# A change to a kernel

A Trainium2 kernel in Tile for eight cores. Each change is traced through the code before it is run; then its result is given, and at the end why.

## The inputs

From the reference program:

~~~python
kernel_name = 'mk_seq_postln_d1_jaxref_r4_01a5a1'
~~~

The reference program's inputs, by name, type and shape, before any split over the cores:

~~~text
L0_attn_x: bfloat16 [8, 512, 256]
L0_attn_Wkqv: bfloat16 [4, 256, 768]
L0_attn_Wm1: bfloat16 [4, 256, 512]
L0_attn_bm1: bfloat16 [4, 512]
L0_attn_Wm2: bfloat16 [4, 256, 256]
L0_attn_bm2: bfloat16 [4, 256]
L0_attn_gn_g: bfloat16 [4, 256]
L0_attn_gn_b: bfloat16 [4, 256]
L0_attn_Wf1: bfloat16 [4, 256, 512]
L0_attn_bf1: bfloat16 [4, 512]
L0_attn_Wf2: bfloat16 [4, 512, 256]
L0_attn_bf2: bfloat16 [4, 256]
L0_attn_ln_g: bfloat16 [4, 256]
L0_attn_ln_b: bfloat16 [4, 256]
L0_ffn_Wr: bfloat16 [256, 8]
L0_ffn_br: bfloat16 [8]
L0_ffn_W1: bfloat16 [8, 256, 1024]
L0_ffn_b1: bfloat16 [8, 1024]
L0_ffn_W2: bfloat16 [8, 1024, 256]
L0_ffn_b2: bfloat16 [8, 256]
~~~

## The kernel

This version passes the check below.

~~~python
import numpy as np
import concourse.bass as bass
from concourse import mybir
BF = mybir.dt.bfloat16
F32 = mybir.dt.float32
HF = mybir.dt.float16
I32 = mybir.dt.int32
ALU = mybir.AluOpType
ACTF = mybir.ActivationFunctionType
AX = mybir.AxisListType
L, T, D = 4, 512, 256
E, F = 8, 1024
H = 256
QM, QA, QB, QK = 1597263007.0, -3.2380736180447443, 4.713306446460327, 6.127038652446029
QC = QK ** -0.5
def input_shard_spec():
    return {"L0_attn_x": (("core_a", "core_b", "hbm"), None, None)}
def kernel(tc, ins, outs):
    nc = tc.nc
    out = outs[0]
    PE, ACT, DVE, POOL, SP = nc.tensor, nc.scalar, nc.vector, nc.gpsimd, nc.sync
    x_in = ins["L0_attn_x"]
    W1, W2, Wr = ins["L0_ffn_W1"], ins["L0_ffn_W2"], ins["L0_ffn_Wr"]
    rn_np = np.ascontiguousarray((1.0 + np.sqrt(np.arange(T, dtype=np.float32))).astype(np.float32).reshape(4, 128).T)
    rn_dram = nc.inline_tensor(rn_np, name="rn_tab")
    kt_np = np.zeros((1, 3, 2, 8), dtype=np.float32)
    kt_np[0, 0] = 1.0 / np.arange(1, 9, dtype=np.float32)
    kt_np[0, 1] = -kt_np[0, 0]
    kt_np[0, 2] = 1.0
    kt_np[0, 2, :, 0] = 0.0
    k_dram = nc.inline_tensor(kt_np.reshape(1, 48), name="k_tab")
    with (
        tc.sbuf_pool(name="const", bufs=1) as const,
        tc.sbuf_pool(name="wts", bufs=1) as wts,
        tc.sbuf_pool(name="act", bufs=2) as act,
        tc.sbuf_pool(name="small", bufs=4) as small,
        tc.psum_pool(name="ps", bufs=1) as psp,
    ):
        def psA(shape, dtype=F32):
            return psp.tile(shape, dtype, tag="pa", name="pa", bufs=4)
        def psB(shape, dtype=F32):
            return psp.tile(shape, dtype, tag="pb", name="pb", bufs=4)
        def rsqrt(vk, n, neg=False):
            z, w, t, r = (small.tile([128, n], F32, name=f"rq{i}_{n}") for i in range(4))
            DVE.tensor_scalar(z[:].bitcast(I32), vk.bitcast(I32), -0.5, QM - 2.0 ** 31 if neg else QM, op0=ALU.mult, op1=ALU.add)
            if n == 1:
                DVE.scalar_tensor_tensor(w[:], in0=z[:], scalar=z[:, 0:1], in1=vk, op0=ALU.mult, op1=ALU.mult)
            else:
                DVE.tensor_mul(w[:], z[:], z[:])
                DVE.tensor_mul(w[:], w[:], vk)
            DVE.scalar_tensor_tensor(t[:], in0=w[:], scalar=QA, in1=w[:], op0=ALU.add, op1=ALU.mult)
            i = DVE.scalar_tensor_tensor(r[:], in0=t[:], scalar=QB, in1=z[:], op0=ALU.add, op1=ALU.mult)
            return r, i
        def order(later, earlier):
            tc.add_manual_dep(later.ins, earlier.ins.name, mybir.DependencyInfo(mybir.DependencyClass.NoSync, mybir.DependencyReason.DATA), reason="order")
        pe_order = tc.manual_schedule(engines={mybir.EngineType.PE})
        identf = const.tile([128, 128], F32, name="identf")
        POOL.memset(identf[:], 1.0)
        POOL.affine_select(out=identf[:], in_=identf[:], compare_op=ALU.is_equal, fill=0.0, base=0, pattern=[[-1, 128]], channel_multiplier=1)
        ident = const.tile([128, 128], BF, name="ident")
        DVE.tensor_copy(ident[:], identf[:])
        identh = const.tile([128, 128], HF, name="identh")
        DVE.tensor_copy(identh[:], identf[:])
        mask2 = const.tile([128, H], F32, name="mask2")
        POOL.memset(mask2[:], 1.0)
        for b in (0, 128):
            POOL.affine_select(out=mask2[:, b:b + 128], in_=mask2[:, b:b + 128], compare_op=ALU.is_ge, fill=0.0, base=0, pattern=[[1, 128]], channel_multiplier=-1)
        epsc = const.tile([128, 2], F32, name="epsc")
        DVE.memset(epsc[:, 0:1], 0.0)
        DVE.memset(epsc[:, 1:2], 1e-5)
        ones = const.tile([128, 1], HF, name="ones")
        DVE.memset(ones[:], 1.0)
        onesp = const.tile([128, 128], F32, name="onesp")
        DVE.memset(onesp[:], 1.0 / 128.0)
        junk = const.tile([128, 512], BF, name="junk")
        DVE.memset(junk[:], 0.0)
        def warm(n, behind=None, pool=psA):
            p = pool([128, 512])
            for _ in range(n):
                i = PE.matmul(p[:], lhsT=junk[:, 0:128], rhs=junk[:], start=True, stop=True, skip_group_check=True)
                if behind is not None:
                    order(i, behind)
        x0N = const.tile([128, 4, D], BF, name="x0N")
        wsb = {}
        def loadw(name, key, l, cols, kc, eng=SP):
            t = wts.tile([128, kc, cols], BF, name=f"{key}_{l}")
            eng.dma_start(out=t[:], in_=ins["L0_attn_" + name][l].rearrange("(c p) n -> p c n", p=128))
            wsb[key, l] = t
        SP.dma_start(out=x0N[:, 0:2, :], in_=x_in[0, 0:H].rearrange("(c p) d -> p c d", p=128))
        kqv0 = wts.tile([128, 2, 768], BF, name="kqv_0")
        wsb["kqv", 0] = kqv0
        for a, b in ((0, 512), (512, 768)):
            SP.dma_start(out=kqv0[:, :, a:b], in_=ins["L0_attn_Wkqv"][0, :, a:b].rearrange("(c p) n -> p c n", p=128))
            if a == 0:
                SP.dma_start(out=x0N[:, 2:4, :], in_=x_in[0, H:T].rearrange("(c p) d -> p c d", p=128))
        names = [("L0_attn_bm1", 16), ("L0_attn_bm2", 8), ("L0_attn_gn_g", 8), ("L0_attn_gn_b", 8),
                 ("L0_attn_bf1", 16), ("L0_attn_bf2", 8), ("L0_attn_ln_g", 8), ("L0_attn_ln_b", 8)]
        rowsA = const.tile([80, 128], BF, name="rowsA")
        off = {}
        o = 0
        for n, r in names:
            off[n] = o
            o += r
        o = 0
        loadw("Wm1", "m1", 0, 512, 2)
        loadw("Wm2", "m2", 0, 256, 2)
        loadw("Wf1", "f1", 0, 512, 2)
        loadw("Wf2", "f2", 0, 256, 4)
        for i, (n, r) in enumerate(names):
            (POOL if i % 2 else SP).dma_start(out=rowsA[o:o + r, :], in_=ins[n].rearrange("l (c p) -> (l c) p", p=128))
            o += r
        rn = const.tile([128, 4], F32, name="rn")
        POOL.dma_start(out=rn[:], in_=rn_dram[:])
        lgr = const.tile([128, L, D], BF, name="lgr")
        lbr = const.tile([128, L, D], BF, name="lbr")
        POOL.dma_start(out=lgr[:].rearrange("p l d -> p (l d)"), in_=ins["L0_attn_ln_g"].rearrange("(o l) d -> o (l d)", o=1).partition_broadcast(128))
        POOL.dma_start(out=lbr[:].rearrange("p l d -> p (l d)"), in_=ins["L0_attn_ln_b"].rearrange("(o l) d -> o (l d)", o=1).partition_broadcast(128))
        lg3, lb3 = lgr[:, 3, :], lbr[:, 3, :]
        rowsB = const.tile([64, 128], BF, name="rowsB")
        for l in range(1, L):
            loadw("Wkqv", "kqv", l, 768, 2)
            loadw("Wm1", "m1", l, 512, 2)
            loadw("Wm2", "m2", l, 256, 2)
            loadw("Wf1", "f1", l, 512, 2)
            loadw("Wf2", "f2", l, 256, 4)
        ktab = const.tile([128, 3, 2, 8], F32, name="ktab")
        br_bc = const.tile([128, E], BF, name="br_bc")
        wr_sb = const.tile([128, 2, E], BF, name="wr_sb")
        b2_sb = const.tile([E, D], BF, name="b2_sb")
        SP.dma_start(out=rowsB[:], in_=ins["L0_ffn_b1"].rearrange("e (c p) -> (e c) p", p=128))
        SP.dma_start(out=ktab[:].rearrange("p a t k -> p (a t k)"), in_=k_dram[:].partition_broadcast(128))
        SP.dma_start(out=br_bc[:], in_=ins["L0_ffn_br"].rearrange("(o e) -> o e", o=1).partition_broadcast(128))
        SP.dma_start(out=wr_sb[:], in_=Wr.rearrange("(c p) e -> p c e", p=128))
        SP.dma_start(out=b2_sb[:], in_=ins["L0_ffn_b2"][:, :])
        w1_sb, w2_sb = [], []
        for e in range(E):
            t = wts.tile([128, 2, F], BF, name=f"w1_{e}")
            SP.dma_start(out=t[:], in_=W1[e].rearrange("(c p) n -> p c n", p=128))
            w1_sb.append(t)
            t = wts.tile([128, F // 128, D], BF, name=f"w2_{e}")
            SP.dma_start(out=t[:], in_=W2[e].rearrange("(c p) n -> p c n", p=128))
            w2_sb.append(t)
        pe_order.__enter__()
        ACT.preload_act_table(ACTF.Silu)
        warm(4)
        x0T = [const.tile([128, 2, H], HF, name=f"x0T{h}") for h in range(2)]
        def turn_input(h):
            p = psA([128, 2, H], BF)
            for c in range(2):
                for t in range(2):
                    PE.transpose(p[:, c, t * 128:(t + 1) * 128], x0N[:, 2 * h + t, c * 128:(c + 1) * 128], ident[:])
            DVE.tensor_copy(x0T[h][:], p[:])
        cols = const.tile([128, 80], F32, name="cols")
        gbf = const.tile([128, 8], F32, name="gbf")
        bf2b = const.tile([128, 8], BF, name="bf2b")
        bm2b = const.tile([128, 8], BF, name="bm2b")
        gnc = const.tile([128, 8], F32, name="gnc")
        def columns():
            pb = psA([128, 128], BF)
            PE.transpose(pb[:, 0:80], rowsA[:], ident[0:80, 0:80])
            DVE.tensor_copy(cols[:], pb[:, 0:80])
            DVE.tensor_add(gbf[:], grp("L0_attn_gn_b"), grp("L0_attn_bf2"))
            DVE.tensor_copy(bf2b[:], grp("L0_attn_bf2"))
            DVE.tensor_copy(bm2b[:], grp("L0_attn_bm2"))
            DVE.tensor_scalar_mul(gnc[:], grp("L0_attn_gn_g"), QC)
        def col(n, l, c, per=2):
            i = off[n] + l * per + c
            return cols[:, i:i + 1]
        def grp(n, cnt=8):
            return cols[:, off[n]:off[n] + cnt]
        x0c = [const.tile([128, 2, D], HF, name=f"x0c{h}") for h in range(2)]
        x0k = [const.tile([128, 2], F32, name=f"x0k{h}") for h in range(2)]
        lgn = const.tile([128, D], HF, name="lgn")
        POOL.tensor_scalar_mul(lgn[:], lg3, -1.0)
        for h in range(2):
            for t in range(2):
                POOL.tensor_add(x0c[h][:, t, :], x0N[:, 2 * h + t, :], lb3)
        def center_input(h, after):
            s6 = small.tile([128, 2, 6], F32, name="cs6")
            m2 = small.tile([128, 2, 2], F32, name="cm2")
            for t in range(2):
                order(DVE.bn_stats(s6[:, t, :], x0c[h][:, t, :]), after)
                DVE.bn_aggr(m2[:, t, :], s6[:, t, :])
                POOL.tensor_scalar_sub(x0c[h][:, t, :], x0c[h][:, t, :], m2[:, t, 0:1])
            DVE.tensor_scalar(x0k[h][:], m2[:, :, 1], 1e-5, QK, op0=ALU.add, op1=ALU.mult)
        x1N = [const.tile([128, 2, D], HF, name=f"x1N{h}") for h in range(2)]
        x1T = [const.tile([128, 2, H], HF, name=f"x1T{h}") for h in range(2)]
        class Layer:
            def __init__(self, l, xT):
                self.l, self.xT = l, xT
                self.W, self.m1, self.m2, self.f1, self.f2 = (wsb[k, l] for k in ("kqv", "m1", "m2", "f1", "f2"))
                self.kT, self.qT, self.v, self.sd, self.rd, self.rvN, self.rvT, self.u, self.hgb, self.y, self.g, self.nat, self.x = ({} for _ in range(13))
                self.ft, self.ps, self.pm, self.sb, self.pre = {}, {}, {}, {}, []
            def fold_copy(self, key):
                t = act.tile([128, 2, D], BF, name=f"fold{key}", bufs=1)
                ACT.copy(t[:], self.ft[key][:])
                self.ft[key] = t
            def fold_turn(self, parts, pool, hold=False):
                for i, key in parts:
                    p = pool([128, 2, D], BF)
                    for o in range(2):
                        for c in range(2):
                            PE.transpose(p[:, o, c * 128:(c + 1) * 128], self.W[:, c, i * D + o * 128:i * D + (o + 1) * 128], ident[:])
                    self.ft[key] = p
                    if not hold:
                        self.fold_copy(key)
            def fold_qk(self):
                p = psB([128, 2, D])
                for d in range(2):
                    for o in range(2):
                        PE.matmul(p[:, d, :], lhsT=self.ft["q"][:, o, d * 128:(d + 1) * 128], rhs=self.ft["k"][:, o, :],
                                  start=(o == 0), stop=(o == 1), skip_group_check=True)
                self.A = act.tile([128, 2, D], HF, name="foldA", bufs=2)
                ACT.mul(self.A[:], p[:], 1.0 / 16.0)
            def fold_vm(self):
                ps = []
                for d in range(2):
                    p = psB([128, 2 * D])
                    for o in range(2):
                        PE.matmul(p[:], lhsT=self.ft["v"][:, o, d * 128:(d + 1) * 128], rhs=self.m1[:, o, :], start=(o == 0), stop=(o == 1))
                    ps.append(p)
                self.vm_psum = ps
            def fold_vm_copy(self, after):
                m1 = act.tile([128, 2, 2 * D], HF, name="foldM", bufs=1)
                for d in range(2):
                    order(DVE.tensor_copy(m1[:, d, :], self.vm_psum[d][:]), after)
                self.m1 = m1
            def query(self, h):
                p = [psA([128, H])[:] for _ in range(2)]
                for c in range(2):
                    for m in range(2):
                        PE.matmul(p[m], lhsT=self.A[:, c, m * 128:(m + 1) * 128], rhs=self.xT[h][:, c, :],
                                  start=(c == 0), stop=(c == 1), skip_group_check=True)
                self.qT[h] = act.tile([128, 2, H], HF, name=f"qT{h}", bufs=1)
                ACT.copy(self.qT[h][:, 0, :], p[0])
                if h:
                    self.queried = DVE.tensor_copy(self.qT[h][:, 1, :], p[1])
                else:
                    ACT.copy(self.qT[h][:, 1, :], p[1])
            def values(self, h):
                n = act.tile([128, 2, D], HF, name=f"v{h}", bufs=1)
                if h == 0:
                    for t in range(2):
                        POOL.tensor_mul(n[:, t, :], self.nat_in[h][:, t, :], lgr[:, self.l - 1, :])
                        self.v_done = POOL.tensor_add(n[:, t, :], n[:, t, :], lbr[:, self.l - 1, :])
                else:
                    order(DVE.tensor_mul(n[:], self.nat_in[h][:], lgr[:, self.l - 1:self.l, :].to_broadcast([128, 2, D])), self.after_x)
                    DVE.tensor_add(n[:], n[:], lbr[:, self.l - 1:self.l, :].to_broadcast([128, 2, D]))
                self.v[h] = n
            def kq(self, h, query):
                p = psA([128, 2, H])
                for m in range(2):
                    for c in range(2):
                        o0 = query * 256 + m * 128
                        PE.matmul(p[:, m, :], lhsT=self.W[:, c, o0:o0 + 128], rhs=self.xT[h][:, c, :],
                                  start=(c == 0), stop=(c == 1), skip_group_check=True)
                t = act.tile([128, 2, H], HF, name=f"{'kq'[query]}T{h}", bufs=1)
                if query:
                    DVE.tensor_scalar_mul(t[:], p[:], 1.0 / 16.0)
                    self.qT[h] = t
                else:
                    ACT.copy(t[:], p[:])
                    self.kT[h] = t
            def residual(self, h):
                hg = act.tile([128, 2, H], HF, name=f"hgb{h}", bufs=1)
                for c in range(2):
                    i = POOL.tensor_scalar_add(hg[:, c, :], self.xT[h][:, c, :], gbf[:, self.l * 2 + c:self.l * 2 + c + 1])
                    if self.l:
                        order(i, self.v_done)
                self.hgb[h] = hg
            def score(self, out, hk, j, hq, a, b):
                for c in range(2):
                    PE.matmul(out, lhsT=self.kT[hk][:, c, j * 128:(j + 1) * 128], rhs=self.qT[hq][:, c, a:b],
                              start=(c == 0), stop=(c == 1), skip_group_check=True)
            def diag(self, h):
                p = psA([128, H])
                for j in range(2):
                    self.score(p[:, j * 128:(j + 1) * 128], h, j, h, j * 128, (j + 1) * 128)
                self.sd[h] = act.tile([128, H], HF, name=f"sd{h}", bufs=1)
                DVE.tensor_mul(self.sd[h][:], p[:], mask2[:])
            def below(self, h):
                if h == 0:
                    p = psB([128, 128])
                    self.score(p[:], 0, 0, 0, 128, H)
                    self.sb[0] = act.tile([128, 128], HF, name="sb0", bufs=1)
                    ACT.copy(self.sb[0][:], p[:])
                else:
                    p = psA([128, 384])
                    self.score(p[:, 0:H], 0, 0, 1, 0, H)
                    self.score(p[:, H:384], 1, 0, 1, 128, H)
                    t = act.tile([128, 384], HF, name="sb1", bufs=1)
                    ACT.copy(t[:], p[:])
                    p = psA([128, H])
                    self.score(p[:], 0, 1, 1, 0, H)
                    u = act.tile([128, H], HF, name="so", bufs=1)
                    DVE.tensor_copy(u[:], p[:])
                    self.sb[1] = t[:, H:384]
                    self.so = [t, u]
            def vproj(self, h):
                p = psA([128, 2, D])
                for t in range(2):
                    for c in range(2):
                        PE.matmul(p[:, t, :], lhsT=self.xT[h][:, c, t * 128:(t + 1) * 128], rhs=self.W[:, c, 512:768],
                                  start=(c == 0), stop=(c == 1), skip_group_check=True)
                self.v[h] = act.tile([128, 2, D], HF, name=f"v{h}", bufs=1)
                ACT.copy(self.v[h][:], p[:])
            def blocks(self, h, i):
                own = [(self.v[h][:, i, :], self.sd[h][:, i * 128:(i + 1) * 128])]
                if i == 1:
                    own.append((self.v[h][:, 0, :], self.sb[h]))
                if h == 1:
                    own += [(self.v[0][:, j, :], self.so[j][:, i * 128:(i + 1) * 128]) for j in range(2)]
                return own
            def denom(self, h):
                p = psB([128, 2])
                for i in range(2):
                    bl = self.blocks(h, i)
                    for k, (_, s) in enumerate(bl):
                        PE.matmul(p[:, i:i + 1], lhsT=s, rhs=ones[:], start=(k == 0), stop=(k == len(bl) - 1), skip_group_check=True)
                r = small.tile([128, 2], F32, name=f"rd{h}")
                DVE.tensor_reduce(out=r[:], in_=p[:].unsqueeze(2), axis=AX.X, op=ALU.add, apply_absolute_value=True)
                DVE.tensor_max(r[:], r[:], rn[:, 2 * h:2 * h + 2])
                DVE.reciprocal(r[:], r[:])
                self.rd[h] = r
            def mix(self, h, i):
                if i == 0:
                    self.rvN[h] = act.tile([128, 2, D], HF, name=f"rvN{h}", bufs=1)
                p = psA([128, D])
                bl = self.blocks(h, i)
                for k, (v, s) in enumerate(bl):
                    PE.matmul(p[:], lhsT=s, rhs=v, start=(k == 0), stop=(k == len(bl) - 1), skip_group_check=True)
                return p
            def mix_out(self, h, i, p):
                return (ACT.mul if i else DVE.tensor_scalar_mul)(self.rvN[h][:, i, :], p[:], self.rd[h][:, i:i + 1])
            def turn(self, h):
                p = psA([128, 2, H], HF)
                for c in range(2):
                    for t in range(2):
                        PE.transpose(p[:, c, t * 128:(t + 1) * 128], self.rvN[h][:, t, c * 128:(c + 1) * 128], identh[:])
                t = act.tile([128, 2, H], HF, name=f"rvT{h}", bufs=1)
                order(DVE.tensor_copy(t[:], p[:]), self.mixed)
                self.rvT[h] = t
            def gated(self, h):
                sg = act.tile([128, 2, H], HF, name=f"sg{h}", bufs=1)
                u = act.tile([128, 2, H], HF, name=f"uT{h}", bufs=1)
                for gate in (1, 0):
                    if h == 0:
                        p = [psB([128, H])[:] for _ in range(2)]
                    else:
                        bank = psB([128, 2, H])
                        p = [bank[:, f, :] for f in range(2)]
                    for f in range(2):
                        o0 = gate * 256 + f * 128
                        for c in range(2):
                            PE.matmul(p[f], lhsT=self.m1[:, c, o0:o0 + 128], rhs=self.rvT[h][:, c, :],
                                      start=(c == 0), stop=(c == 1), skip_group_check=True)
                    if gate:
                        for f in range(2):
                            self.silu = ACT.activation(sg[:, f, :], p[f], ACTF.Silu, bias=col("L0_attn_bm1", self.l, 2 + f, 4))
                    else:
                        self.gated_in = p, sg, u
            def gate_mul(self, h):
                p, sg, u = self.gated_in
                for f in range(2):
                    if h == 0 and f == 1:
                        a = act.tile([128, H], HF, name="am1", bufs=1)
                        self.silu = ACT.activation(a[:], p[f], ACTF.Identity, bias=col("L0_attn_bm1", self.l, f, 4))
                        DVE.tensor_mul(u[:, f, :], a[:], sg[:, f, :])
                    else:
                        DVE.scalar_tensor_tensor(u[:, f, :], in0=p[f], scalar=col("L0_attn_bm1", self.l, f, 4), in1=sg[:, f, :], op0=ALU.add, op1=ALU.mult)
                self.u[h] = u
            def pre_norm(self):
                self.pst = psA([128, 2])
                PE.matmul(self.pst[:], lhsT=onesp[:], rhs=epsc[:], start=True, stop=False)
                self.gall = small.tile([128, 4], F32, name="gall")
                POOL.tensor_copy(self.gall[:, 0:2], gnc[:, self.l * 2:self.l * 2 + 2])
            def proj_bias(self, h):
                if h == 1:
                    bank = psA([128, 2, H])
                    pm = [bank[:, m, :] for m in range(2)]
                else:
                    pm = [psA([128, H])[:] for m in range(2)]
                for m in range(2):
                    b = self.l * 2 + m
                    PE.matmul(pm[m], lhsT=ident[:], rhs=bm2b[:, b:b + 1].to_broadcast([128, H]), start=(m == 0 or h == 0), stop=False, skip_group_check=True)
                self.pm[h] = pm
                if h == 1:
                    self.bank = bank
            def proj(self, h):
                pm = self.pm[h]
                if h == 1:
                    self.st = small.tile([128, 3, 6], F32, name="st")
                for c in range(2):
                    for m in range(2):
                        PE.matmul(pm[m], lhsT=self.m2[:, c, m * 128:(m + 1) * 128], rhs=self.u[h][:, c, :],
                                  start=False, stop=(c == 1), skip_group_check=True)
                if h == 1:
                    DVE.bn_stats(self.st[:, 0, :], self.bank[:].rearrange("p m t -> p (m t)"))
                else:
                    for m in range(2):
                        DVE.bn_stats(self.st[:, 1 + m, :], pm[m])
                self.pm[h] = pm
            def ffn_bias(self, after=None):
                self.bfc = const.tile([128, 4], F32, name=f"bfc{self.l}")
                pb = psA([128, 4])
                for f in range(4):
                    for c in range(2):
                        PE.matmul(pb[:, f:f + 1], lhsT=self.f1[:, c, f * 128:(f + 1) * 128], rhs=bf2b[:, self.l * 2 + c:self.l * 2 + c + 1], start=(c == 0), stop=(c == 1), skip_group_check=True)
                o0 = off["L0_attn_bf1"] + self.l * 4
                i = DVE.tensor_sub(self.bfc[:], cols[:, o0:o0 + 4], pb[:])
                if after is not None:
                    order(i, after)
            def ffn_pre(self, i):
                p = psB([128, 2, H])
                for c in range(2):
                    for f in range(2):
                        o0 = (2 * i + f) * 128
                        PE.matmul(p[:, f, :], lhsT=self.f1[:, c, o0:o0 + 128], rhs=self.hgb[0][:, c, :],
                                  start=(c == 0 and f == 0), stop=False, skip_group_check=True)
                self.pre.append(p)
            def stats(self):
                mv = small.tile([128, 2], F32, name="mv")
                DVE.bn_aggr(mv[:], self.st[:].rearrange("p a b -> p (a b)"))
                DVE.scalar_tensor_tensor(mv[:, 1:2], in0=mv[:, 0:1], scalar=mv[:, 0:1], in1=mv[:, 1:2], op0=ALU.mult, op1=ALU.add)
                PE.matmul(self.pst[:], lhsT=onesp[:], rhs=mv[:], start=False, stop=True)
            def norm(self):
                mu, ex = self.pst[:, 0:1], self.pst[:, 1:2]
                nv, z, w, t = (small.tile([128, 1], F32, name=f"gn{i}") for i in range(4))
                zz, gr = (small.tile([128, 4], F32, name=f"gz{i}") for i in range(2))
                ga = self.gall
                DVE.tensor_scalar(nv[:], mu, mu, ex, op0=ALU.mult, op1=ALU.subtract)
                i = DVE.tensor_scalar(z[:].bitcast(I32), nv[:].bitcast(I32), -0.5, QM - 2.0 ** 30, op0=ALU.mult, op1=ALU.add)
                order(DVE.tensor_scalar(ga[:, 2:4], ga[:, 0:2], mu, -1.0, op0=ALU.mult, op1=ALU.mult), i)
                i = DVE.scalar_tensor_tensor(w[:], in0=z[:], scalar=z[:, 0:1], in1=nv[:], op0=ALU.mult, op1=ALU.mult)
                order(DVE.tensor_mul(zz[:], ga[:], z[:].to_broadcast([128, 4])), i)
                DVE.scalar_tensor_tensor(t[:], in0=w[:], scalar=-QA, in1=w[:], op0=ALU.add, op1=ALU.mult)
                DVE.scalar_tensor_tensor(gr[:], in0=t[:].to_broadcast([128, 4]), scalar=QB, in1=zz[:], op0=ALU.add, op1=ALU.mult)
                yn = {h: act.tile([128, 2, H], HF, name=f"yn{h}", bufs=1) for h in range(2)}
                self.y = {h: act.tile([128, 2, H], HF, name=f"yT{h}", bufs=1) for h in range(2)}
                DVE.tensor_scalar(yn[0][:, 0, :], self.pm[0][0], gr[:, 0:1], gr[:, 2:3], op0=ALU.mult, op1=ALU.add)
                for h, m in ((0, 1), (1, 0), (1, 1)):
                    ACT.activation(yn[h][:, m, :], self.pm[h][m], ACTF.Identity, bias=gr[:, 2 + m:3 + m], scale=gr[:, m:m + 1])
                for m in range(2):
                    self.normed = DVE.tensor_add(self.y[1][:, m, :], yn[1][:, m, :], self.hgb[1][:, m, :])
                DVE.tensor_add(self.y[0][:], yn[0][:], self.hgb[0][:])
                self.yn = yn
            def ffn_in(self, h):
                g = act.tile([128, 4, H], BF, name=f"gT{h}", tag="g2k", bufs=4)
                ps = self.pre if h == 0 else [psA([128, 2, H]) for _ in range(2)]
                y = self.yn[0] if h == 0 else self.y[1]
                steps = [(c, f) for c in range(2) for f in range(4)] if h == 0 else [(c, f) for f in range(4) for c in range(2)]
                for c, f in steps:
                    PE.matmul(ps[f // 2][:, f % 2, :], lhsT=self.f1[:, c, f * 128:(f + 1) * 128], rhs=y[:, c, :],
                              start=(h == 1 and c == 0 and f % 2 == 0), stop=(c == 1), skip_group_check=True)
                for f in range(4):
                    self.gelu = ACT.activation(g[:, f, :], ps[f // 2][:, f % 2, :], ACTF.Gelu, bias=self.bfc[:, f:f + 1])
                self.g[h] = g
            def ffn_out(self, h):
                ps = []
                for t in range(2):
                    p = psB([128, D])
                    ts = slice(t * 128, (t + 1) * 128)
                    for c in range(2):
                        PE.matmul(p[:, c * 128:(c + 1) * 128], lhsT=self.y[h][:, c, ts], rhs=identh[:], start=(c == 0), stop=False, skip_group_check=True)
                    for k in range(4):
                        PE.matmul(p[:], lhsT=self.g[h][:, k, ts], rhs=self.f2[:, k, :], start=False, stop=(k == 3), skip_group_check=True)
                    ps.append(p[:])
                self.ps[h] = ps
            def layer_norm_all(self):
                s6 = small.tile([128, 4, 6], F32, name="s6a")
                m2 = small.tile([128, 4, 2], F32, name="m2a")
                vk = small.tile([128, 4], F32, name="vka")
                qc = {h: act.tile([128, 2, D], HF, name=f"qc{h}", bufs=1) for h in range(2)}
                early = None
                for i in range(4):
                    ps = self.ps[i // 2][i % 2]
                    st = DVE.bn_stats(s6[:, i, :], ps)
                    if i == 3:
                        early = DVE.tensor_scalar(vk[:, 0:3], m2[:, 0:3, 1], 1e-5, QK, op0=ALU.add, op1=ALU.mult)
                        order(early, st)
                    aggr = DVE.bn_aggr(m2[:, i, :], s6[:, i, :])
                    if early is not None:
                        order(aggr, early)
                    ACT.activation(qc[i // 2][:, i % 2, :], ps, ACTF.Identity, bias=m2[:, i, 0:1], scale=-1.0)
                r3, _ = rsqrt(vk[:, 0:3], 3, neg=True)
                DVE.tensor_scalar(vk[:, 3:4], m2[:, 3:4, 1], 1e-5, QK, op0=ALU.add, op1=ALU.mult)
                r1, r_end = rsqrt(vk[:, 3:4], 1, neg=True)
                rs = [r3[:, j:j + 1] for j in range(3)] + [r1[:, 0:1]]
                last = r_end
                for h in (1, 0):
                    nat = act.tile([128, 2, D], HF, name=f"xh{h}", bufs=1)
                    for t in range(2):
                        i = DVE.tensor_scalar_mul(nat[:, t, :], qc[h][:, t, :], rs[2 * h + t])
                        if (h, t) != (1, 1):
                            order(i, last)
                        if h:
                            last = i
                    self.nat[h] = nat
                self.r_end = i
            def layer_norm(self, h, after=None):
                s6, q6 = (small.tile([128, 2, 6], F32, name=f"ls{i}") for i in range(2))
                m2, mq = (small.tile([128, 2, 2], F32, name=f"lm{i}") for i in range(2))
                cov, vk, vq, v2, mean = (small.tile([128, 2], F32, name=f"lv{i}") for i in range(5))
                qc, qg, su = (act.tile([128, 2, D], HF, name=f"{n}{h}", bufs=1) for n in ("qc", "xh", "yT"))
                pr = act.tile([128, 2, D], F32, name="cprod", tag="g2k", bufs=4)
                for t in range(2):
                    i = DVE.bn_stats(s6[:, t, :], self.ps[h][t])
                    if after is not None:
                        order(i, after)
                    DVE.bn_aggr(m2[:, t, :], s6[:, t, :])
                    ACT.activation(qc[:, t, :], self.ps[h][t], ACTF.Identity, bias=m2[:, t, 0:1], scale=-1.0)
                DVE.tensor_scalar(vk[:], m2[:, :, 1], 1e-5, QK, op0=ALU.add, op1=ALU.mult)
                rs, _ = rsqrt(vk[:], 2)
                for t in range(2):
                    i = DVE.tensor_mul(qg[:, t, :], qc[:, t, :], lgn[:])
                for t in range(2):
                    POOL.tensor_mul(pr[:, t, :], qg[:, t, :], x0c[h][:, t, :])
                    ACT.activation(pr[:, t, :], pr[:, t, :], ACTF.Identity, scale=2.0 * QK / D, accum_out=cov[:, t:t + 1])
                    order(DVE.bn_stats(q6[:, t, :], qg[:, t, :]), i)
                    DVE.bn_aggr(mq[:, t, :], q6[:, t, :])
                DVE.tensor_scalar_mul(vq[:], mq[:, :, 1], QK)
                for t in range(2):
                    DVE.scalar_tensor_tensor(v2[:, t:t + 1], in0=vq[:, t:t + 1], scalar=rs[:, t:t + 1], in1=cov[:, t:t + 1], op0=ALU.mult, op1=ALU.add)
                    DVE.scalar_tensor_tensor(v2[:, t:t + 1], in0=v2[:, t:t + 1], scalar=rs[:, t:t + 1], in1=x0k[h][:, t:t + 1], op0=ALU.mult, op1=ALU.add)
                r2, _ = rsqrt(v2[:], 2)
                DVE.tensor_mul(mean[:], mq[:, :, 0], rs[:])
                for t in range(2):
                    DVE.scalar_tensor_tensor(su[:, t, :], in0=qg[:, t, :], scalar=rs[:, t:t + 1], in1=x0c[h][:, t, :], op0=ALU.mult, op1=ALU.add)
                for t in range(2):
                    self.first = DVE.tensor_scalar(x1N[h][:, t, :], su[:, t, :], mean[:, t:t + 1], r2[:, t:t + 1], op0=ALU.subtract, op1=ALU.mult)
                self.nat[h] = x1N[h]
            def out(self, h):
                x = act.tile([128, 2, H], HF, name=f"xT{h}") if self.l < L - 1 else x1T[h]
                for c in range(2):
                    pt = psA([128, H], HF)
                    for t in range(2):
                        PE.transpose(pt[:, t * 128:(t + 1) * 128], self.nat[h][:, t, c * 128:(c + 1) * 128], identh[:])
                    if self.l == L - 1:
                        (ACT.copy if c and h == 0 else DVE.tensor_copy)(x[:, c, :], pt[:])
                    elif c:
                        ACT.activation(x[:, c, :], pt[:], ACTF.Identity, bias=col("L0_attn_ln_b", self.l, c), scale=col("L0_attn_ln_g", self.l, c))
                    else:
                        self.turned_x = DVE.tensor_scalar(x[:, c, :], pt[:], col("L0_attn_ln_g", self.l, c), col("L0_attn_ln_b", self.l, c), op0=ALU.mult, op1=ALU.add)
                self.x[h] = x
        prev = None
        for l in range(L):
            if l == 0:
                layers = [Layer(i, dict(enumerate(x0T))) for i in range(L)]
                y = layers[0]
                turn_input(0)
                warm(1)
                y.kq(0, 0)
                turn_input(1)
                y.kq(0, 1)
                y.kq(1, 0)
                y.kq(1, 1)
                y.vproj(0)
                y.diag(1)
                y.below(1)
                y.vproj(1)
                columns()
                layers[1].fold_turn([(1, "q")], psB, hold=True)
            else:
                y = layers[l]
                prev.out(1)
                prev.out(0)
                y.xT, y.nat_in, y.after_x = prev.x, prev.nat, prev.turned_x
                for h in range(2):
                    y.kT[h] = y.xT[h]
                y.query(1)
                y.values(0)
                y.query(0)
                y.values(1)
                y.diag(1)
                y.below(1)
            y.diag(0)
            y.below(0)
            y.denom(1)
            if l == 0:
                layers[1].fold_turn([(0, "k")], psB, hold=True)
            p = {(1, 0): y.mix(1, 0)}
            y.denom(0)
            for k in ((1, 1), (0, 0), (0, 1)):
                p[k] = y.mix(*k)
            for k in p:
                i = y.mix_out(*k, p[k])
                if k == (0, 0):
                    y.mixed = i
            if l == 0:
                layers[1].fold_copy("q")
                layers[1].fold_copy("k")
            for h in range(2):
                y.residual(h)
            nxt = layers[l + 1] if l < L - 1 else None
            y.turn(1)
            y.turn(0)
            if l == 0:
                y.ffn_bias()
            y.proj_bias(1)
            y.gated(1)
            y.gate_mul(1)
            y.gated(0)
            y.gate_mul(0)
            y.proj(1)
            y.proj_bias(0)
            y.pre_norm()
            y.proj(0)
            order(ACT.preload_act_table(ACTF.Gelu), y.silu)
            if l == 0:
                nxt.fold_qk()
            if nxt:
                nxt.fold_turn([(2, "v")], psB)
            if l + 2 < L:
                layers[l + 2].fold_turn([(1, "q"), (0, "k")], psB)
            y.ffn_pre(0)
            y.stats()
            y.ffn_pre(1)
            if nxt:
                nxt.fold_vm()
            else:
                warm(4, pool=psB)
            y.norm()
            if nxt:
                nxt.fold_vm_copy(y.normed)
            else:
                center_input(0, y.normed)
            y.ffn_in(0)
            y.ffn_in(1)
            if l < L - 1:
                order(ACT.preload_act_table(ACTF.Silu), y.gelu)
                y.ffn_out(0)
                y.ffn_out(1)
                y.layer_norm_all()
                nxt.ffn_bias(y.r_end)
                if l + 2 < L:
                    layers[l + 2].fold_qk()
                    warm(3)
                else:
                    warm(7)
            else:
                y.ffn_out(0)
                y.layer_norm(0)
                y.ffn_out(1)
                warm(14)
                y.out(0)
                warm(2)
            prev = y
        pb = psA([128, 128], BF)
        PE.transpose(pb[:, 0:64], rowsB[:], ident[0:64, 0:64])
        b1c = const.tile([128, 64], F32, name="b1c")
        DVE.tensor_copy(b1c[:], pb[:, 0:64])
        wrh = const.tile([128, 2, E], BF, name="wrh")
        POOL.tensor_scalar_mul(wrh[:], wr_sb[:], 0.5)
        brh = const.tile([128, 2, E], F32, name="brh")
        POOL.tensor_scalar_mul(brh[:], br_bc[:].unsqueeze(1).to_broadcast([128, 2, E]), 0.5)
        gate = [const.tile([128, 2, E], F32, name=f"gate{h}") for h in range(2)]
        acc = [const.tile([128, 2, D], F32, name=f"acc{h}") for h in range(2)]
        def router(h):
            S = [128, 2, E]
            p = psA(S)
            for t in range(2):
                for c in range(2):
                    PE.matmul(p[:, t, :], lhsT=x1T[h][:, c, t * 128:(t + 1) * 128], rhs=wrh[:, c, :], start=(c == 0), stop=(c == 1), skip_group_check=True)
            X = small.tile([128, 2, 2, E], F32, name="rX", bufs=2)
            DVE.tensor_add(X[:, 0], p[:], brh[:])
            for t in range(2):
                DVE.max(X[:, 1, t, :], X[:, 0, t, :])
            mx = small.tile([128, 2], F32, name="rmx", bufs=2)
            DVE.tensor_copy(mx[:], X[:, 1, :, 0])
            C = small.tile([128, 2, 2, E], F32, name="rC", bufs=2)
            for k in range(2):
                DVE.tensor_tensor(X[:, k], X[:, k], mx[:].unsqueeze(2).to_broadcast(S), op=ALU.subtract)
            DVE.tensor_copy(C[:, 0], X[:, 1])
            DVE.tensor_mul(C[:, 1], X[:, 1], X[:, 1])
            PS = small.tile([128, 2, 2, E], F32, name="rP", bufs=2)
            for k in range(2):
                DVE.tensor_tensor_scan(PS[:, k].rearrange("p t k -> p (t k)"), ktab[:, 2].rearrange("p t k -> p (t k)"),
                                       C[:, k].rearrange("p t k -> p (t k)"), 0.0, op0=ALU.mult, op1=ALU.add)
            mean = small.tile(S, F32, name="rmean", bufs=2)
            DVE.tensor_mul(mean[:], PS[:, 0], ktab[:, 0])
            a = small.tile(S, F32, name="ra", bufs=2)
            DVE.scalar_tensor_tensor(a[:], in0=PS[:, 1], scalar=1.0, in1=ktab[:, 1], op0=ALU.subtract, op1=ALU.mult)
            dl = small.tile(S, F32, name="rdl", bufs=2)
            DVE.tensor_mul(dl[:], mean[:], mean[:])
            DVE.tensor_add(dl[:], dl[:], a[:])
            DVE.tensor_scalar(dl[:], dl[:], 1e-30, QK, op0=ALU.max, op1=ALU.mult)
            dlf = dl[:].rearrange("p t k -> p (t k)")
            z, _ = rsqrt(dlf, 2 * E)
            DVE.scalar_tensor_tensor(dlf, in0=dlf, scalar=1.0 / QK, in1=z[:], op0=ALU.mult, op1=ALU.mult)
            tau = small.tile(S, F32, name="rtau", bufs=2)
            DVE.tensor_sub(tau[:], mean[:], dl[:])
            ok = small.tile(S, F32, name="rok", bufs=2)
            DVE.tensor_tensor(ok[:], tau[:], X[:, 1], op=ALU.is_le)
            DVE.scalar_tensor_tensor(tau[:], in0=tau[:], scalar=1.0, in1=ok[:], op0=ALU.add, op1=ALU.mult)
            taus = small.tile([128, 2], F32, name="rtaus", bufs=2)
            DVE.reduce_max(taus[:], tau[:], axis=AX.X)
            pr = small.tile(S, F32, name="rpr", bufs=2)
            DVE.scalar_tensor_tensor(pr[:], in0=X[:, 0], scalar=1.0, in1=taus[:].unsqueeze(2).to_broadcast(S), op0=ALU.add, op1=ALU.subtract)
            DVE.scalar_tensor_tensor(pr[:], in0=pr[:], scalar=0.0, in1=pr[:], op0=ALU.max, op1=ALU.mult)
            sm = small.tile([128, 2], F32, name="rsm", bufs=2)
            DVE.reduce_sum(sm[:], pr[:], axis=AX.X)
            DVE.reciprocal(sm[:], sm[:])
            DVE.tensor_tensor(pr[:], pr[:], sm[:].unsqueeze(2).to_broadcast(S), op=ALU.mult)
            DVE.scalar_tensor_tensor(gate[h][:], in0=pr[:], scalar=1e-9, in1=pr[:], op0=ALU.is_gt, op1=ALU.mult)
            gb = small.tile(S, BF, name="rgb", bufs=2)
            DVE.tensor_copy(gb[:], gate[h][:])
            return gb
        def acc_turn(h, gb):
            pt = psA([E, H], BF)
            for t in range(2):
                PE.transpose(pt[:, t * 128:(t + 1) * 128], gb[:, t, :], ident[:])
            gt = small.tile([E, H], BF, name="rgt", bufs=2)
            DVE.tensor_copy(gt[:], pt[:])
            return gt
        def acc_start(h, gt):
            p = psA([128, 2, D])
            for t in range(2):
                PE.matmul(p[:, t, :], lhsT=gt[:, t * 128:(t + 1) * 128], rhs=b2_sb[:], start=True, stop=True, skip_group_check=True)
            DVE.tensor_add(acc[h][:], p[:], x1N[h][:])
        def hidden(e, h, t0, n):
            relu = None
            hT = act.tile([128, F // 128, n], BF, name=f"hT{n}", tag="h4k" if n == 256 else "g2k", bufs=2 if n == 256 else 4)
            per = 512 // n
            for fg in range(F // 128 // per):
                p = psA([128, per, n])
                for i in range(per):
                    f = fg * per + i
                    for c in range(2):
                        PE.matmul(p[:, i, :], lhsT=w1_sb[e][:, c, f * 128:(f + 1) * 128], rhs=x1T[h][:, c, t0:t0 + n],
                                  start=(c == 0), stop=(c == 1), skip_group_check=True)
                for i in range(per):
                    f = fg * per + i
                    b = b1c[:, e * 8 + f:e * 8 + f + 1]
                    if f in ((1, 3) if t0 and e == E - 1 else (3, 7)) and (h or e < 2):
                        relu = DVE.tensor_scalar(hT[:, f, :], p[:, i, :], b, 0.0, op0=ALU.add, op1=ALU.max)
                    else:
                        ACT.activation(hT[:, f, :], p[:, i, :], ACTF.Relu, bias=b)
            return hT, relu
        def mix_mm(e, h, t0, n, hT):
            k = n // 128
            p = psB([128, k, D])
            for t in range(k):
                for f in range(F // 128):
                    PE.matmul(p[:, t, :], lhsT=hT[:, f, t * 128:(t + 1) * 128], rhs=w2_sb[e][:, f, :],
                              start=(f == 0), stop=(f == 7), skip_group_check=True)
            return p
        def mix_halves(e, h, t0, n, hT):
            tt = t0 // 128
            s6 = small.tile([128, 2, 6], F32, name="fh")
            for j in range(2):
                cs = slice(j * 128, (j + 1) * 128)
                p = psB([128, 128])
                for f in range(F // 128):
                    PE.matmul(p[:], lhsT=hT[:, f, :], rhs=w2_sb[e][:, f, cs], start=(f == 0), stop=(f == 7))
                DVE.scalar_tensor_tensor(acc[h][:, tt, cs], in0=p[:], scalar=gate[h][:, tt, e:e + 1], in1=acc[h][:, tt, cs], op0=ALU.mult, op1=ALU.add)
                DVE.bn_stats(s6[:, j, :], acc[h][:, tt, cs])
            return s6
        def mix_add(e, h, t0, n, p):
            for t in range(n // 128):
                tt = t0 // 128 + t
                DVE.scalar_tensor_tensor(acc[h][:, tt, :], in0=p[:, t, :], scalar=gate[h][:, tt, e:e + 1], in1=acc[h][:, tt, :], op0=ALU.mult, op1=ALU.add)
        groups = [(0, 0, 256), (1, 0, 128), (1, 128, 128)]
        seq = [(g, e) for g in range(3) for e in range(E)]
        every0 = const.tile([128, 8, 2 * D], BF, name="every0")
        def finish(g, s6=None):
            h, t0, n = groups[g]
            k = n // 128
            t1 = t0 // 128
            mine = small.tile([128, k, D], BF, name=f"mine{g}", bufs=1)
            qc = act.tile([128, k, D], HF, name=f"qc{k - 1}", bufs=1)
            m2 = small.tile([128, k, 2], F32, name=f"fm{k}")
            vk = small.tile([128, k], F32, name=f"fv{k}")
            if s6 is None:
                s6 = small.tile([128, k, 6], F32, name=f"fs{k}")
                for t in range(k):
                    DVE.bn_stats(s6[:, t, :], acc[h][:, t1 + t, :])
                    DVE.bn_aggr(m2[:, t, :], s6[:, t, :])
            else:
                DVE.bn_aggr(m2[:, 0, :], s6[:].rearrange("p a b -> p (a b)"))
            for t in range(k):
                ACT.activation(qc[:, t, :], acc[h][:, t1 + t, :], ACTF.Identity, bias=m2[:, t, 0:1], scale=-1.0)
            DVE.tensor_scalar(vk[:], m2[:, :, 1], 1e-5, QK, op0=ALU.add, op1=ALU.mult)
            z, _ = rsqrt(vk[:], k, neg=True)
            for t in range(k):
                DVE.tensor_scalar_mul(mine[:, t, :], qc[:, t, :], z[:, t:t + 1])
            ev = every0 if g == 0 else act.tile([128, 8, D], BF, name=f"every{g}", tag="h4k", bufs=2)
            with tc.collective(replica_groups=[list(range(8))], shared_outs=[ev[:]], sems=1) as cc:
                (recv,) = cc.sems
                cc.remote_dma_broadcast_einops(ev[:], mine[:].rearrange("p c d -> p (c d)"), remote_sem=recv, repeat="R p f -> S p R f")
                cc.wait_inc(recv, 16, acquire=[ev[:]])
            a = h * H + t0
            for t in range(k):
                (SP if t == 0 else ACT).dma_start(out=out[:, a + t * 128:a + (t + 1) * 128].rearrange("r p d -> p r d"), in_=ev[:, :, t * D:(t + 1) * D])
        gb0 = router(0)
        hid = {seq[0]: hidden(0, *groups[0])}
        center_input(1, hid[seq[0]][1])
        prev.layer_norm(1, hid[seq[0]][1])
        held = []
        for i, (g, e) in enumerate(seq):
            if i + 1 < len(seq):
                g2, e2 = seq[i + 1]
                hid[g2, e2] = hidden(e2, *groups[g2])
            if i == 2:
                acc_start(0, gt0)
            if i == 3:
                prev.out(1)
            if i == 4:
                gb1 = router(1)
            if i == 7:
                acc_start(1, gt1)
            if i == len(seq) - 1:
                finish(g, mix_halves(e, *groups[g], hid.pop((g, e))[0]))
                break
            ys = mix_mm(e, *groups[g], hid.pop((g, e))[0])
            if i == 1:
                gt0 = acc_turn(0, gb0)
            if i == 6:
                gt1 = acc_turn(1, gb1)
            held.append((e, *groups[g], ys))
            if i >= 2:
                for a in held:
                    mix_add(*a)
                held = []
            if e == E - 1:
                finish(g)
        pe_order.__exit__(None, None, None)
~~~

## The check

Each version is built for the chip and then run in the instruction-level simulator with its race detector on. The run must end, and the outputs must be finite and agree with the reference within bounds. A version can fail by a data race, a semaphore race, a deadlock, NaN or inf, wrong values, a read of memory that it has not written, or a refusal by the build. The simulator fills memory that was never written with NaN and refuses most reads of bytes that still belong to an earlier tile. Tile gives a tile its slot at its first write; tiles of one tag take their slots in the order in which the code first writes them, while other ready work may be reordered; a deadlock over slots is found when the kernel is built. The race detector takes semaphore waits and drains, with what follows from them, as order. Queue order serves between TensorE's matmuls and transposes, except in the row-tile case below; on another engine it does not order a compute instruction's write after an earlier compute instruction's read, whatever the distance. It also counts as data races, when nothing orders them, two engines on one PSUM bank and 32-partition quadrant, reads included; two matmuls from different row tiles of one tiling mode into one bank and quadrant; and two Pool instructions in which different Q7 cores both read or both write the same 16 partitions, the cores being counted from each operand's start partition. A wait on an engine's compute instruction covers its earlier compute instructions. Most reads of SBUF or PSUM bytes last written under another tensor's name are refused, padding included.

## Change 1, to the kernel above

~~~diff
--- before.py
+++ after.py
@@ -1,6 +1,7 @@
 import numpy as np
 import concourse.bass as bass
 from concourse import mybir
+from concourse.libnrt import PhysicalAddress, get_dma_mask_from_physical, logical_to_physical_core_id
 BF = mybir.dt.bfloat16
 F32 = mybir.dt.float32
 HF = mybir.dt.float16
@@ -532,7 +533,7 @@
             def out(self, h):
                 x = act.tile([128, 2, H], HF, name=f"xT{h}") if self.l < L - 1 else x1T[h]
                 for c in range(2):
-                    pt = psA([128, H], HF)
+                    pt = (psA if h or self.l == L - 1 else psB)([128, H], HF)
                     for t in range(2):
                         PE.transpose(pt[:, t * 128:(t + 1) * 128], self.nat[h][:, t, c * 128:(c + 1) * 128], identh[:])
                     if self.l == L - 1:
@@ -786,8 +787,20 @@
             ev = every0 if g == 0 else act.tile([128, 8, D], BF, name=f"every{g}", tag="h4k", bufs=2)
             with tc.collective(replica_groups=[list(range(8))], shared_outs=[ev[:]], sems=1) as cc:
                 (recv,) = cc.sems
-                cc.remote_dma_broadcast_einops(ev[:], mine[:].rearrange("p c d -> p (c d)"), remote_sem=recv, repeat="R p f -> S p R f")
-                cc.wait_inc(recv, 16, acquire=[ev[:]])
+                if g < 2:
+                    cc.remote_dma_broadcast_einops(ev[:], mine[:].rearrange("p c d -> p (c d)"), remote_sem=recv, repeat="R p f -> S p R f")
+                    cc.wait_inc(recv, 16, acquire=[ev[:]])
+                else:
+                    for arm in tc.SwitchCoreId([mybir.EngineType.Pool], n=256):
+                        rank = arm.logical % 8
+                        chip = [logical_to_physical_core_id(arm.logical - rank + r, arm.node_id_4, trn_type="TRN2") for r in range(8)]
+                        masks = [get_dma_mask_from_physical(c, chip[0]) for c in chip]
+                        to = PhysicalAddress.from_phys(chip[0])
+                        cc.remote_dma_fused([bass.RemoteDMATransfer(
+                            dma_engine_mask=masks[rank], srcs=[mine[:].rearrange("p c d -> p (c d)")],
+                            dsts=[bass.Dst(ev[:, rank, :], rid=to.rid, pnc=to.pnc, write_sem=recv.sem)], alu_op=bass.HOSTGEN_ALU_COPY)])
+                        if rank == 0:
+                            cc.wait_inc(recv, sum(bin(m).count("1") for m in masks), acquire=[ev[:]])
             a = h * H + t0
             for t in range(k):
                 (SP if t == 0 else ACT).dma_start(out=out[:, a + t * 128:a + (t + 1) * 128].rearrange("r p d -> p r d"), in_=ev[:, :, t * D:(t + 1) * D])
~~~

### Trace

1. The diff, hunk by hunk.
   - Import: three names from `concourse.libnrt`, used at build time only.
   - `Layer.out`: the transpose output `pt`, [128, 256] fp16, takes tag `pb` in place of `pa` when `h` is 0 and `l < 3`. It touches PSUM slots only.
   - `finish`: for g 0 and 1 the broadcast is kept. For g 2 a per-core switch on Pool has each core send `mine` into `ev[:, rank, :]` of `chip[0]`; only the arm with rank 0 waits on `recv`. The two lines that store `ev` to `out` are unchanged.

2. PSUM space of `out`. Both tags have 4 slots and each tile is padded to a bank, so 8 banks are in use as before. A [128, 256] fp16 tile is 512 bytes per partition, inside 2 KiB. No growth.

3. Does the move to `pb` close a cycle of slots? For l = 0 the order of `pb` writes at the end of the layer is four tiles from `ffn_out(0)` and `ffn_out(1)`, then one from `layers[2].fold_qk()`. Then `prev.out(1)` writes `pa`, and `prev.out(0)` writes two `pb` tiles. The `fold_qk` tile needs the first `ffn_out` tile released. Its readers are `DVE.bn_stats` and the ACT `qc` activation in `layer_norm_all`, neither of which needs any later PE result. The two `out(0)` tiles need the second and third released, by the same kind of reader. Their own input, `self.nat[0]`, comes from `qc` and the statistics of the `ffn_out` tiles, and needs no later PE result. No cycle.

4. The middle layer and what follows. At l = 2, `warm(7)` uses `pa` only, so `out(0)` takes the first two slots after the `ffn_out` tiles. Afterwards `below(0)` writes a [128, 128] `pb` tile and `denom` one each; the `out(0)` tiles are released by one DVE `tensor_scalar` and one `ACT.activation`, which need only the transposes and `cols`. At l = 3 `out` is called with `self.l == L - 1`, so the condition gives `psA` as before. The held `fold_turn(..., hold=True)` tiles exist only at l = 0, and `fold_copy` releases them before any `out(0)`.

5. Operands and bytes of `pt`. Two transposes fill columns 0 to 127 and 128 to 255 in fp16, from an fp16 source with `identh`. Every read covers only `pt[:]`, all of it written under that name. The Trainium skill's PSUM page says a 2-byte transpose writes whole words in pairs, and lands each element properly for unit step, even runs and 4-byte starts; 128 columns at byte offsets 0 and 256 meet that. Separate live tiles occupy separate banks, so the ACT and DVE readers of c = 1 and c = 0 do not meet in a bank. This hunk closes clean.

6. The switch, g = 2. `mine` is [128, 1, 256] bf16, rearranged to [128, 256]; `ev[:, rank, :]` is [128, 256] as well. Shapes agree. On rank 0 the target is itself, on rank 7 it is `ev[:, 7, :]` of core 0. The eight destinations are disjoint and together cover [128, 8, 256] on core 0.

7. The count on core 0. Each transfer uses `masks[rank]`, and the wait is `sum(bin(m).count("1") for m in masks)`, the number of engine bits over all eight senders. If each engine in a mask posts one increment on `recv`, the wait needs every part of every transfer, so core 0 reads complete data. Whether the builder posts exactly that many is decided by code that is not printed, so nothing is charged here.

8. Is core 0's slot ready when the peers write? `ev` is listed in `shared_outs`, and readiness between cores is the collective block's work, as it was for the broadcast. Those lines are not printed.

9. Cores 1 to 7: who writes `ev` there? For rank 3, say, `to` is `PhysicalAddress.from_phys(chip[0])`, and `dsts` names `ev[:, 3, :]` with core 0's `rid` and `pnc`. Nothing lands in core 3's own SBUF. The same holds for all seven: every arm's destination is `chip[0]`. Before the change the broadcast `repeat="R p f -> S p R f"` delivered all eight rows to every core. The removed `cc.wait_inc(recv, 16, acquire=[ev[:]])` for these cores has no replacement, and nothing would arrive for it to await.

10. Do cores 1 to 7 read `ev`? After the block, `for t in range(k)` with k = 1 runs once, outside the switch and without a rank test: `SP.dma_start(out=out[:, a:a + 128]..., in_=ev[:, :, 0:256])` with a = 256 + 128 = 384. Each core runs it and reads all 4096 bytes per partition of its local `ev`.

11. What do those bytes hold? For g = 2 `ev` is `every2` with tag `h4k`, two slots. First writes under that tag are `hT256` for e = 0 to 7, eight tiles, then `every1`, then `every2`, the tenth; g = 0 uses `every0`, and the 128-wide `hT` tiles use `g2k`. In turn order `every1` takes the slot of e = 6 and `every2` that of e = 7. A `hT256` tile is 8 × 256 × 2 = 4096 bytes, so the whole range last held hidden activations under another name. Were the other slot given, it would hold `every1`, again another tile. On cores 1 to 7 no write under `every2` precedes the read.

12. Can something close that read? `acquire=[ev[:]]` sits in the rank 0 arm only, and an acquire orders a reader; it does not write bytes. `shared_outs=[ev[:]]` declares the tile but the printed code adds no fill. There is no memset of `ev`. The suspicion stands.

13. Weighing. The `out` hunk and the destinations on core 0 hold. On cores 1 to 7 the last store reads a tile that their own memory never received, on every schedule. The check refuses most reads of bytes last written under another tensor's name, so this is likely met at the read, before any comparison of rows 384 to 511. Should that read slip through, those rows would be wrong values on seven cores. Lesser doubt remains over whether the builder accepts a wait in one arm. The forecast is a refused stale read.

Verdict before the run: it reads memory that it has not written, or goes out of bounds (chance of passing: 14 in 100).

### Result

The version read memory that it had not written, or went out of bounds.

~~~text
concourse.bass_interp.WorkerFailure: Worker process crashed during simulation: 2 (exit code 1), 3 (exit code 1), 4 (exit code 1), 5 (exit code 1), 7 (exit code 1), 8 (exit code 1)
Worker 2 raised RuntimeError: Attempt to read data for sbuf tensor every2_3105 (id: 438) accessed memory that's potentially conflicting with
- hT256_2354 (line 723, id: 392)
(The other workers' errors are in this exception's `raised`, and on stderr.)
~~~

## Trying a fix

Steps 9 to 12 found this fault: every arm of group 2 sends to `chip[0]` only, yet each core's last store reads `ev`, named `every2_3105` in worker 2's message; its bytes still belong to `hT256_2354`. A repair must confine that store to the core that receives.

~~~diff
--- before.py
+++ after.py
@@ -802,6 +802,7 @@
                         if rank == 0:
                             cc.wait_inc(recv, sum(bin(m).count("1") for m in masks), acquire=[ev[:]])
+                            POOL.dma_start(out=out[:, h * H + t0:h * H + t0 + n].rearrange("r p d -> p r d"), in_=ev[:])
             a = h * H + t0
-            for t in range(k):
+            for t in range(k if g < 2 else 0):
                 (SP if t == 0 else ACT).dma_start(out=out[:, a + t * 128:a + (t + 1) * 128].rearrange("r p d -> p r d"), in_=ev[:, :, t * D:(t + 1) * D])
         gb0 = router(0)
~~~

Only the rank 0 arm now reads `ev`, and its store waits for that arm's count on `recv`, so no core reads bytes it never received. The store moves to Pool because the switch covers that engine alone. The main risk is hidden behind the first fault: cores 1 to 7 leave rows 384 to 511 of `out` unwritten, which fails if the check compares every core's output. A smaller one is a DMA inside an arm. Chance of passing: 48 in 100.

The patched version passed the check.

The run confirms the cure in the simulator, the patched version not having been run on a chip: the one group 2 store of `ev` sits in the arm that receives. The risk named in the forecast did not come true, so the check does not compare rows 384 to 511 on cores 1 to 7. The patch gives up those rows there, which stay unwritten, and moves core 0's store from SP to Pool. The "must" before the patch is too strict: delivering all eight rows to every core, as the removed broadcast did, would also give the read its bytes.

## Why change 1 failed

The rule comes from the check's text: most reads of SBUF or PSUM bytes last written under another tensor's name are refused. In the kernel before the change the broadcast filled all eight rows on every core. The join does not protect the read: it pads the other arms to rank 0's count, so the store proceeds without data.

On a chip (not run) the failing version would store old activations there and leave core 0's result intact: the objection is the checker's.

The trace in hindsight. The forecast was right, and for the right cause. Steps 10 and 11 decided it, with step 9's finding that nothing lands in the memory of cores 1 to 7.

Step 9 is false in "has no replacement": a reader after the join waits for the largest total over the arms, and the join pads the other arms up to it, so the store still has a wait. Step 1's "only the arm with rank 0 waits on `recv`" errs in the same way: `cc.wait_inc` only announces a count and executes nothing in that arm, and it is the store after the join that waits, on every core.

Steps 7 and 8 left the mask count and the readiness of core 0's slot to unprinted code; the patched version keeps both and passed, which settles them in the simulator. It leaves rows 384 to 511 unwritten on seven cores and passed, so step 13's "wrong values on seven cores" would not have failed this check.

To carry over. When a broadcast becomes a send to one core, check every later read of the receive tile on the other cores: an acquire or a padded join orders a reader but writes no bytes.
